# A change to a kernel

A Trainium2 kernel in raw Bass. Each change is traced through the code before it is run; then its result is given, and at the end why.

## The inputs

From the reference program:

~~~python
kernel_name = 'mk_recurrent_d2_jaxref_r4_14fd29'
~~~

The reference program's inputs, by name, type and shape:

~~~text
L0_attn_x: float32 [2, 2048, 256]
L0_attn_Wq: float32 [256, 256]
L0_attn_bq: float32 [256]
L0_attn_Wk: float32 [256, 256]
L0_attn_bk: float32 [256]
L0_attn_Wv: float32 [256, 256]
L0_attn_bv: float32 [256]
L0_attn_Wo: float32 [256, 256]
L0_attn_bo: float32 [256]
L0_attn_layerscale: float32 [256]
L0_ffn_router_weight: float32 [16, 256]
L0_ffn_e_bias: float32 [16]
L0_ffn_gate_w: float32 [16, 128, 256]
L0_ffn_up_w: float32 [16, 128, 256]
L0_ffn_down_w: float32 [16, 256, 128]
L0_ffn_sh_gate_w: float32 [256, 256]
L0_ffn_sh_up_w: float32 [256, 256]
L0_ffn_sh_down_w: float32 [256, 256]
L1_attn_k: float32 [2048, 256]
L1_attn_v: float32 [2048, 256]
L1_ffn_W1: float32 [1024, 256]
L1_ffn_b1: float32 [1024]
L1_ffn_W2: float32 [256, 1024]
L1_ffn_b2: float32 [256]
~~~

## The kernel

This version passes the check below. Parts that the changes do not touch are left out, as marked.

~~~python
from contextlib import ExitStack
import math
import concourse.bass as bass
from concourse import mybir
P = 128
D = 256
KC = D // P
B, S = 2, 2048
T = B * S
TT = T // P
G4 = 4
NCH = TT // G4
CW = G4 * P
E = 16
TOPK, GROUPS, GTOP = 4, 4, 2
ROUTE_SCALE = 2.5
EPG = E // GROUPS
NE = E + 2
IM = 128
NSLOT_T = TOPK * T // P + E
NSLOT = NSLOT_T * P
# ... lines 22 to 25 left out
EPS = 1e-5
# ... lines 27 to 45 left out
def build(nc, a, out):
    with ExitStack() as ctx:
# ... lines 48 to 56 left out
        yg_d = dram("yg_d", [NSLOT, D])
# ... lines 58 to 66 left out
        x_c, s0_c, xn_c, moe_c, x1_c, f_c = (chunks(v) for v in (x_rows, s0_d, xn_d, moe_d, x1_d, f_d))
        out_c = chunks(out.rearrange("b s d -> (b s) d"))
        xn_t, sh_t, moe_t = (v.rearrange("(n p) d -> n p d", p=P) for v in (xn_d, sh_d, moe_d))
# ... lines 70 to 74 left out
        reg_e = sb("reg_e", [P, NE * 512 + NE * D])
# ... lines 76 to 82 left out
        vb = vp
# ... lines 84 to 114 left out
        slot_i = sb("slot_i", [P, TOPK, TT], I32)
# ... lines 116 to 128 left out
        icol = sb("icol", [P, 4, TOPK], I32)
        xin = sb("xin", [P, 2, G4, D])
# ... lines 131 to 140 left out
        xn = reg_w[:, 0:2048].rearrange("p (b m d) -> p b m d", b=2, d=D)
# ... lines 142 to 148 left out
        cross_h = kb1[:, 2048:4096].rearrange("p (b t e) -> p b t e", b=4, e=E)
# ... lines 150 to 156 left out
        YR = 4
        yg = reg_e[:, 9216:9216 + YR * TOPK * D].rearrange("p (r k d) -> p r k d", r=YR, d=D)
        ysh = reg_e[:, 6144:6144 + YR * D].rearrange("p (r d) -> p r d", d=D)
        cres = reg_e[:, 8704:9216].rearrange("p (r d) -> p r d", d=D)
# ... lines 161 to 171 left out
        st_vb = reg_e[:, 9216:9216 + 4096].rearrange("p (n d) -> p n d", d=D)
# ... lines 173 to 192 left out
        bank = ([ctx.enter_context(nc.psum_tensor(f"bank{i}", [P, 512], F32)) for i in range(4)] +
                [sums[:, i * 512:(i + 1) * 512] for i in range(4)])
        s_bank, a_bank = bank[:4], bank[4:]
        x_all = reg_qk[:, :].rearrange("p (n m d) -> p n m d", m=G4, d=D)
        xn4 = [xn[:, 0, :, :], xn[:, 1, :, :], xin[:, 0, :, :], xin[:, 1, :, :]]
# ... lines 198 to 206 left out
        KN = NB // P // 2
# ... lines 208 to 212 left out
        def rows(ap):
            return ap.rearrange("(t p) d -> p t d", p=P)
# ... lines 215 to 220 left out
        def one(ap, n):
            return ap[bass.ds(n, 1)].rearrange("o p m d -> p (o m) d")
        SX = 2 * NCH
        def first_step(c):
            return isinstance(c, int) and c == 0
        def by(eng, n, m, body, head=0, pauses={}):
            for c in range(head):
                body(c, c % m, c // m, True)
            cuts = [head] + [c for c in pauses if c < n - m] + [n - m]
            for lo, hi in zip(cuts, cuts[1:]):
                if lo in pauses:
                    pauses[lo]()
                if hi > lo:
                    with eng.Fori(lo // m, hi // m) as g:
                        for i in range(m):
                            body(m * g + i, i, g, True)
            if n - m in pauses:
                pauses[n - m]()
            for i in range(m):
                body(n - m + i, i, n // m - 1, False)
        CR = 4
        def at(k):
            return k + 1 + CR
        def open_(eng, *sems):
            for q in sems:
                eng.sem_inc(q, CR)
        def gate(eng, waits):
            for q, count in waits:
                eng.wait_ge(q, count)
        ld = {n: sem("ld_" + n) for n in ("qk", "o_v", "rw", "gate_up", "down", "sh", "bank", "w12", "small", "vb")}
# ... lines 251 to 258 left out
        ex = {n: sem("ex_" + n) for n in ("turned", "hi", "lo")}
# ... lines 260 to 318 left out
        xn_st = [sem(f"xn_st{i}") for i in range(2)] + q4_st
        XN0 = 16 * (NCH // 4)
        ln = {n: sem("ln_" + n) for n in ("mv", "ve", "rs", "nmr", "xn", "mm", "hi", "lo")}
# ... lines 322 to 324 left out
        shx = {n: sem("shx_" + n) for n in ("gu", "sig", "t1", "h", "hi", "lo", "dn", "ev")}
        eo_ld = sem("eo_ld")
        pk_made = sem("pk_made")
        col_made, col_seen = sem("col_made"), sem("col_seen")
        rt_col = sem("rt_col")
        cross_made = sem("cross_made")
# ... lines 331 to 333 left out
        rex_st = [sem(f"rex_st{i}") for i in range(2)]
        zero_st = sem("zero_st")
        zero_src = sem("zero_src")
# ... lines 337 to 343 stand in the diff
        sh_ld, SH0 = xr_ld, 16 * (TT // 4)
        y_ld = [sem(f"y_ld{i}") for i in range(YR)]
        cb_step, cb_sig, cb_done = sem("cb_step"), sem("cb_sig"), sem("cb_done")
        cb_st = [sem(f"cb_st{i}") for i in range(2)]
        rt_sel, rt_cnt = sem("rt_sel"), sem("rt_cnt")
        q4 = {n: sem("q4_" + n) for n in ("m2", "x1", "mv", "ve", "rs", "nmr", "xn", "t1", "h1", "l1",
                                         "gm", "nn", "rn", "qs", "t2", "h2", "l2")}
        g_ld = [sem(f"g_ld{i}") for i in range(2)]
        q4_ld = [sem(f"q4_ld{i}") for i in range(2)]
        vb_hi, vb_lo = sem("vb_hi"), sem("vb_lo")
        mixes = []
        mx_first, mx_act, mx_hi, mx_lo, mx_second, mx_read, mx_evac = (
            sem("mx_" + n) for n in ("first", "act", "hi", "lo", "second", "read", "evac"))
        mx_st = [[sem(f"mx_st{n}{i}") for i in range(2)] for n in ("a", "f")]
        class Mix:
# ... lines 359 to 384 left out
            def ch(self, c):
                return self.c0 + c
            def st(self, g):
                return 16 * (self.s0 + g) + 16
        THREE = ((0, 0), (1, 0), (0, 1))
        at_mix = [Mix(S // CW, S // P,
# ... lines 391 to 407 left out
        end_x = [(ln["lo"], at(2 * NCH - 1)), (w_lo, WP_SLOT)]
        end_ex = [(ex["lo"], at(EX_JOBS - 1)), (ex["hi"], at(EX_JOBS - 1))]
        end_pj = [[(pj[n], at((b + 1) * (S // P) - 1)) for n in ("qlo", "vlo")] for b in range(B)]
        end_sc = [(q, 16 * TT) for q in xr_st]
        end_sh = [(shx["ev"], at(SX - 1)), (shx["lo"], at(SX - 1)), (rt_done, 1), (w_lo, W_SLOTS)]
        end_rt = [(rt_done, 2)]
        end_mo = [(rex["ev"], at(NSLOT_T // 2 - 1))] + [(q, 16 * (NSLOT_T // 4) + 16) for q in rex_st]
        end_late = [(tn_made, 2), (kn_step, 3 * KC)]
# ... lines 416 to 423 stand in the diff
        @block.sync
        def _(sp):
            def load(dst, src, name, **how):
                sp.dma_start(dst, src, **how).then_inc(ld[name], 16)
            for q in shx_st + rex_st + cb_st + [q for m in mx_st for q in m]:
                sp.sem_inc(q, 16)
            def load_x_all(c):
                sp.dma_start(x_all[:, c, :, :], x_c[c]).then_inc(x_ld[c], 16)
# ... lines 432 to 434 left out
            load(st_wq, rows(a["L0_attn_Wq"]), "qk")
            load(st_wk, rows(a["L0_attn_Wk"]), "qk")
            load(st_wo, rows(a["L0_attn_Wo"]), "o_v")
            load(st_wv, rows(a["L0_attn_Wv"]), "o_v")
            load_x_all(2)
            load(st_sg, rows(a["L0_ffn_sh_gate_w"]), "sh")
            load(st_su, rows(a["L0_ffn_sh_up_w"]), "sh")
            load(st_sd, rows(a["L0_ffn_sh_down_w"]), "sh")
            for c in range(3, NCH):
# ... lines 444 to 449 stand in the diff
                    load_small(bias3[r:r + 1, n * D:(n + 1) * D], row1(a[name]))
            load_small(bvf[:, :], a["L0_attn_bv"].rearrange("(t p) -> p t", p=P), allow_slow_non_contiguous=True)
            for dst, name in ((eb_b, "L0_ffn_e_bias"), (bo_b, "L0_attn_bo"), (ls_b, "L0_attn_layerscale"),
# ... lines 453 to 461 stand in the diff
                load(st_down[:, :, t, :], a["L0_ffn_down_w"][:, t * P:(t + 1) * P, :].rearrange("e h i -> h e i"),
                     "down")
# ... lines 464 to 474 left out
            def load_xr(c, i, g, more):
                if not first_step(g):
                    sp.wait_ge(xr_st[i], 16 * TOPK * g)
                sp.dma_start(xr[:, i, :], xn_t[bass.ds(c, 1)].rearrange("o p d -> p (o d)")).then_inc(xr_ld[i], 16)
# ... lines 479 to 492 left out
            def load_slots(c, r):
                sp.dma_start(xs[:, r, :, :], one(xg_p, c)).then_inc(rex_ld[r], 16)
# ... lines 495 to 513 left out
            def slots(c, i, g, more):
# ... lines 515 to 517 left out
                sp.dma_start(one(yg_p, c), yres[:, i % 2, :, :]).then_inc(rex_st[i % 2], 16)
# ... lines 519 to 522 left out
            def load_shared(c, i):
                sp.dma_start(ysh[:, i, :], sh_t[bass.ds(c, 1)].rearrange("o p d -> p (o d)")
                             ).then_inc(sh_ld[i], 16)
            for c in range(YR):
                load_shared(c, c)
            def load_parts(n, i):
                sp.dma_start(gin[i], one(moe_c, n)).then_inc(g_ld[i], 16)
                sp.dma_start(sin[i], one(s0_c, n)).then_inc(g_ld[i], 16)
            def load_x(n, i):
                sp.dma_start(xin[:, i, :, :], one(x_c, n)).then_inc(q4_ld[i], 16)
# ... lines 533 to 579 stand in the diff
                    ff_store(c - 1, (c - 1) % 2, None, None)
            def load2(n, i):
                sp.dma_start(gl[i], one(f_c, n)).then_inc(bk_ld[i], 16)
                sp.dma_start(xl[i], one(x1_c, n)).then_inc(bk_ld[i], 16)
            sp.wait_ge(ff_mix.stored[0], ff_mix.st(NCH // 2))
# ... lines 585 to 593 left out
            def out_halves(c, i):
                for h in range(2):
                    sp.wait_ge(bk_mix.evac_done, at(bk_mix.ch(c)) + h)
                    sp.dma_start(out_c[c][:, 2 * h:2 * h + 2, :], fbuf[i][:, 2 * h:2 * h + 2, :]
                                 ).then_inc(bk_mix.stored[i], 16)
# ... lines 599 to 606 left out
            sp.wait_ge(bk_mix.stored[0], bk_mix.st(NCH // 2))
            sp.wait_ge(bk_mix.stored[1], bk_mix.st(NCH // 2) + 16)
        @block.gpsimd
        def _(pool):
            pool.memset(ident[:, :], 0.0).then_inc(ident_zero, 1)
            pool.wait_ge(ident_zero, 1)
            pool.affine_select(out=ident[:, :], in_=ident[:, :], compare_op=ALU.not_equal, fill=1.0, base=0,
                               pattern=[[-1, P]], channel_multiplier=1).then_inc(ready_id, 1)
# ... lines 615 to 617 left out
            pool.affine_select(out=before_h[:, :], in_=before_h[:, :], compare_op=ALU.is_ge, fill=0.0, base=-1,
                               pattern=[[1, P]], channel_multiplier=-1).then_inc(ready_id, 1)
            pool.memset(ones_h[:, :], 1.0).then_inc(ready_id, 1)
# ... lines 621 to 635 stand in the diff
                pool.tensor_tensor(sx_hT[1][:, c2, e % 2, :], sx_hh[:, e % 2, :], sx_hT[0][:, c2, e % 2, :],
                                   ALU.subtract).then_inc(shx["lo"], 1)
            by(pool, SX, 4, shared_lo)
            def scatter_row(c, k):
                at_slot = bass.IndirectOffsetOnAxis(ap=slot_i[:, k, c:c + 1], axis=0)
                pool.indirect_dma_start(out=xg_d, out_offset=at_slot, in_=xr[:, c % 4, :], in_offset=None
                                        ).then_inc(xr_st[c % 4], 16)
            beside = [0, 0] + [1 if t < 4 or t % 2 else 2 for t in range(2, S // P)]
            ROWS_BESIDE = sum(beside)
            def rows_beside(c):
                return range(sum(beside[:c]), sum(beside[:c + 1]))
            def scatter(c):
                pool.wait_ge(xr_ld[c % 4], 16 * (c // 4) + 16)
                pool.tensor_copy(icol[:, c % 4, :], slot_i[:, :, c]).then_inc(col_made, 1)
                pool.wait_ge(col_made, c - ROWS_BESIDE // TOPK + 1)
                pool.sem_inc(col_seen, 1)
                for k in range(TOPK):
                    at_slot = bass.IndirectOffsetOnAxis(ap=icol[:, c % 4, k:k + 1], axis=0)
                    pool.indirect_dma_start(out=xg_d, out_offset=at_slot, in_=xr[:, c % 4, :], in_offset=None
                                            ).then_inc(xr_st[c % 4], 16)
            def gather_row(c, k):
                at_slot = bass.IndirectOffsetOnAxis(ap=slot_i[:, k, c:c + 1], axis=0)
                pool.indirect_dma_start(out=yg[:, c % YR, k, :], out_offset=None, in_=yg_d, in_offset=at_slot
# ... lines 659 to 675 stand in the diff
                for k in range(KC):
                    src = st_k[:, k * KN:(k + 1) * KN, :]
                    pool.tensor_scalar(kn[0][k], src, K_S, None, ALU.mult).then_inc(kn_step, 1)
                    pool.wait_ge(kn_step, 3 * k + 1)
                    pool.tensor_scalar(src, src, K_S, None, ALU.mult).then_inc(kn_step, 1)
                    pool.wait_ge(kn_step, 3 * k + 2)
                    pool.tensor_tensor(kn[1][k], src, kn[0][k], ALU.subtract).then_inc(kn_step, 1)
# ... lines 683 to 702 left out
            for b in range(B):
# ... lines 704 to 707 left out
                def qk_rows(c, i, g, more):
# ... lines 709 to 712 left out
                    if b == 0 and c >= 2:
# ... lines 714 to 716 left out
                        for r in rows_beside(c):
                            if r % TOPK == 0:
                                pool.wait_ge(xr_ld[r // TOPK % 4], 16 * (r // TOPK // 4) + 16)
# ... lines 720 to 729 left out
            def row_powers(c):
                i = c % 2
                pool.wait_ge(q4["ve"], at(c))
                pool.wait_ge(q4["xn"], at(c - 2))
# ... lines 734 to 753 left out
        def _(pe):
# ... lines 755 to 758 left out
            def turn_weights(s):
                if s >= 3:
                    pe.wait_ge(w_lo, s - 2)
                if s == RW:
                    pe.wait_ge(ld["rw"], 16)
                    for k in range(KC):
                        mm = pe.transpose(w_bank(s)[:, k * E:(k + 1) * E], st_rw[:, k * P:(k + 1) * P], ident[0:E, 0:E])
                elif s < WP_SLOT:
                    need, blocks = jobs[s - 1][0:2]
                    pe.wait_ge(ld[need[0]], 16 * {"qk": 2, "o_v": 2, "sh": 3}[need[0]])
# ... lines 769 to 791 left out
            def route(c):
                pe.wait_ge(ln["lo"], at(2 * c + 1))
# ... lines 794 to 948 left out
            def turn_late(c, j):
# ... lines 950 to 953 left out
                flat, lo = (tern_flat, c * (8 * P)) if n == 0 else (kn_flat, ((c + 2) & 3) * (4 * 8 * P) + (n - 1) * 8 * P)
# ... lines 955 to 970 left out
            def attention_loop(m, tile_ready, rows_ready, beside):
                def second(c, j):
# ... lines 973 to 975 left out
                    if j == 0:
                        pe.wait_ge(m.evac_read, at(m.ch(c - 2)))
# ... lines 978 to 995 left out
            def mix(m, at_step=None, tile_ready=None, rows_ready=None, chunk_ready=None, sums_free=None, side=None,
                    head=2, ahead=None):
                def second(c, i, j):
                    k = m.step(c, j)
                    pe.wait_ge(m.lo_done, at(k))
                    if first_step(c) and rows_ready:
                        rows_ready(j)
                    if j == 0:
                        pe.wait_ge(m.evac_read, at(m.ch(c - 2)))
                        if sums_free:
                            sums_free(c)
                    for q in range(G4):
                        for n, (x, y) in enumerate(m.pass2):
                            part = (ah, al)[x]
                            mm = pe.matmul(a_bank[2 * i + q // 2][:, (q % 2) * D:(q % 2 + 1) * D],
                                           part[:, j % 4, q * P:(q + 1) * P], m.second(y, j),
                                           start=(j == 0 and n == 0 and q % 2 == 0),
                                           stop=(j == m.nt - 1 and n == len(m.pass2) - 1 and q % 2 == 1),
                                           skip_group_check=True)
                        if q == 1 and m is bk_mix and isinstance(c, int) and c == NCH - 1 and j == m.nt - 1:
                            mm.then_inc(m.second_done, 1)
                    mm.then_inc(m.second_done, 1)
                def chunk(c, i, g, more):
                    for j in range(m.nt):
                        if j + 2 < m.nt:
                            first(m, c, j + 2, tile_ready, chunk_ready)
                        elif more or i == 0:
                            first(m, c + 1, j + 2 - m.nt, tile_ready, chunk_ready)
                        elif ahead:
                            ahead(j + 2 - m.nt)
                        second(c, i, j)
                        if at_step:
                            at_step(m.nt * c + j)
                        if side:
                            side(c, i, j)
                by(pe, m.nch, 2, chunk, head=head)
# ... lines 1032 to 1034 left out
            for b in range(B):
# ... lines 1036 to 1067 left out
                if b == 0:
                    pe.wait_ge(mx_act, at(at_mix[0].step(S // CW - 1, S // P - 1)))
# ... lines 1070 to 1072 left out
            pe.wait_ge(mx_evac, at(at_mix[1].ch(S // CW - 2)))
            def rows_turned(c):
                pe.wait_ge(q4["l1"], at(2 * c + 1))
            def turn_x(c, b, ps):
                pe.wait_ge(q4["xn"], at(c))
                for m in range(2):
                    for k in range(KC):
                        mm = pe.transpose(ps[:, k * D + m * P:k * D + (m + 1) * P],
                                          xn_rows(c)[:, 2 * b + m, k * P:(k + 1) * P], ident[:, :])
                mm.then_inc(q4["t1"], 1)
# ... lines 1083 to 1089 left out
            def products_read(c):
                if c == 0:
                    pe.wait_ge(gram_lo, 1)
# ... lines 1093 to 1105 stand in the diff
                    elif c + 1 < NCH:
                        pe.wait_ge(q4["l1"], at(2 * (c + 1) + 1))
                    else:
                        pe.wait_ge(q4["l2"], at(2 * (c - 2) + 1))
                    turn_queries(c - 1, j // 2 - 2, s_bank[3])
                gram_products(c, i, j)
            def gram_products(c, i, j):
                if not 2 <= j < 2 + G4:
                    return
                t = j - 2
                if t == 0:
                    pe.wait_ge(mx_read, at(ff_mix.ch(c - 1)))
# ... lines 1118 to 1138 left out
            def beside_bank(c, i, j):
                if first_step(c) and j == 5:
                    pe.wait_ge(mx_read, at(ff_mix.ch(NCH - 1)))
# ... lines 1142 to 1162 left out
        def _(act):
# ... lines 1164 to 1190 left out
            def norm_x(c):
                i = c % 2
                act.wait_ge(ln["nmr"], at(c))
                if c >= 4:
                    act.wait_ge(ln["mm"], at(2 * (c - 4) + 1))
                    act.wait_ge(xn_st[c % 4], 16 * (c // 4))
                for m in range(G4):
                    ins = act.activation(xn4[c % 4][:, m, :], x_all[:, c, m, :], ACT.Identity,
                                         bias=nmr[:, i, m:m + 1], scale=rstd[:, i, m:m + 1])
                    if m % 2:
                        ins.then_inc(ln["xn"], 1)
# ... lines 1202 to 1255 left out
            def routed_experts():
                def rows_hi(c, i):
                    act.wait_ge(rex["xt"], at(c))
                    act.wait_ge(rex["gu"], at(c - 2))
                    copy(xgT[0][:, i, :, :], s_bank[2 + i][:, :].rearrange("p (k c) -> p k c", k=KC), X_S, rex["xh"])
# ... lines 1261 to 1280 left out
            def experts_sigmoid(t, r):
                act.wait_ge(cb_step, TOPK * (t + 1) + CR)
                act.wait_ge(cb_done, at(t - 2))
                act.activation(sgc[:, r, :], cres[:, r, :], ACT.Sigmoid).then_inc(cb_sig, 1)
# ... lines 1285 to 1297 left out
            def store_rows(b, c, i):
                act.wait_ge(mx_evac, at(at_mix[b].ch(c)))
                act.dma_start(one(s0_c, b * (S // CW) + c), at_rows[b][i]).then_inc(at_mix[b].stored[i], 16)
            def attend(m, c, j):
                k = m.step(c, j)
                act.wait_ge(m.first_done, at(k))
                act.wait_ge(m.lo_done, at(k - 2))
                act.activation(att[:, j % 2, :], m.s_ps(j)[0][:, :], m.func,
# ... lines 1306 to 1320 stand in the diff
                            attend(m, c, j)
                        if side:
                            side(c, j)
                by(act, m.nch, 2, chunk, head=m.nch - 2 if m is ff_mix else 2)
                if at_step:
                    for j in range(2 if store == 1 else 4):
                        at_step(m.nch, j)
            shared_expert()
            before = end_sh
            for b in range(B):
# ... lines 1331 to 1345 left out
                def rows_hi(t, i, g, more):
                    if more or i < 2:
                        values_hi(t + 2, i + 2)
                    if not more and i == 2:
                        attend(at_mix[b], 0, 0)
                    if more or i < 3:
                        norm_rows(t + 1, i + 1)
                    if b == 0 and first_step(t):
                        act.wait_ge(rt_done, 2)
                    act.wait_ge(pj["tr"], at(first_t + t))
                    copy(qkT[0][:, :, bass.ds(t * P, P)],
                         qk_ps(i, more)[:, :].rearrange("p (k c) -> p k c", k=2 * KC), X_S, pj["qhi"])
                    if not more and i == 2:
                        attend(at_mix[b], 0, 1)
# ... lines 1360 to 1370 left out
            def norm_x1(c):
                i = c % 2
                act.wait_ge(q4["nmr"], at(c))
                act.wait_ge(q4["nn"], at(2 * (c - 3) + 1))
                act.wait_ge(q4["qs"], at(c - 3))
                for m in range(G4):
                    ins = act.activation(xn_rows(c)[:, m, :], xin[:, i, m, :], ACT.Identity, bias=nmr[:, i, m:m + 1],
                                         scale=rstd[:, i, m:m + 1])
                ins.then_inc(q4["xn"], 1)
            def half_cols(c, b):
                return slice(c * CW + b * D, c * CW + (b + 1) * D)
            def rows_hi(c, b, ps):
                act.wait_ge(q4["t1"], at(2 * c + b))
                copy(xT[0][:, :, half_cols(c, b)], ps[:, :].rearrange("p (k c) -> p k c", k=KC), 1.0, q4["h1"])
            def scale_queries(c):
# ... lines 1386 to 1388 left out
                for m in range(G4):
                    ins = act.activation(qs[:, m, :], xn_rows(c)[:, m, :], ACT.Copy, scale=rn2[:, i, m:m + 1])
                ins.then_inc(q4["qs"], 1)
            def queries_hi(c, b, ps):
# ... lines 1393 to 1399 stand in the diff
                act.wait_ge(mx_second, at(ff_mix.step(c, FF // P - 1)))
                act.wait_ge(ff_mix.stored[i], ff_mix.st(c // 2))
                for h in range(2):
# ... lines 1403 to 1406 left out
                act.wait_ge(mx_read, at(ff_mix.ch(c)))
                act.sem_inc(mx_evac, 1)
# ... lines 1409 to 1420 stand in the diff
                    bank_hi(c)
                elif j == 6 and c:
# ... lines 1423 to 1434 stand in the diff
            attend(bk_mix, 0, 0)
            queries_hi(NCH - 2, 1, s_bank[3])
# ... lines 1437 to 1439 left out
            def last_queries_hi(c, j):
                if first_step(c) and j in (9, 10):
# ... lines 1442 to 1448 left out
        def _(dve):
# ... lines 1450 to 1466 left out
            dve.tensor_reduce(same_e[:, :], ident[:, :].rearrange("p (t e) -> p e t", e=E), AXX, ALU.add
                              ).then_inc(cross_made, 1)
            dve.wait_ge(cross_made, 1)
            dve.tensor_copy(same_eh[:, :], same_e[:, :]).then_inc(cross_made, 1)
            dve.tensor_copy(cross_h.rearrange("p b t e -> p (b t) e"),
                            spread(same_e[:, :].rearrange("p (o e) -> p o e", o=1), 1, 4 * TT)).then_inc(cross_made, 1)
# ... lines 1473 to 1494 left out
            def value_bias():
                dve.wait_ge(ld["small"], 16 * 10)
                for t in range(KC):
                    dve.tensor_scalar(bvt[:, t, :], onesf[:, 0:33], bvf[:, t:t + 1], WQK_S, ALU.mult, ALU.mult
                                      ).then_inc(bv_step, 1)
                dve.wait_ge(bv_step, 2)
# ... lines 1501 to 1518 stand in the diff
                low(dst[1][:, :, cols], banks[b][:, :].rearrange("p (k c) -> p k c", k=KC), scale,
                    dst[0][:, :, cols], done)
            def shifts(c, i, q, per=1):
                dve.wait_ge(q["rs"], at(c))
                dve.wait_ge(q["xn"], at(per * (c - 1) - 1))
# ... lines 1524 to 1543 stand in the diff
                count[0] += 1
                ins.then_inc(rt_step, 1)
                dve.wait_ge(rt_step, count[0])
            def beats(vals, n, beat, xs):
                bt = beat[:, :, :].rearrange("p t (x y) -> p t x y", x=n)
                for x in xs:
                    for lo_, hi_, op in ((0, x, ALU.is_ge), (x + 1, n, ALU.is_gt)):
# ... lines 1551 to 1554 left out
            def routing():
# ... lines 1556 to 1592 left out
                dve.tensor_scalar(sel_h[:, :], erank, TOPK - 0.5, None, ALU.is_lt).then_inc(rt_sel, 1)
# ... lines 1594 to 1641 left out
                dve.tensor_copy(slot_i[:, :, :], slot_f.rearrange("p (k t) -> p k t", k=TOPK)).then_inc(rt_done, 1)
# ... lines 1643 to 1708 left out
            def experts_silu(t, r):
                dve.wait_ge(cb_sig, at(t))
                dve.tensor_tensor(cres[:, r, :], cres[:, r, :], sgc[:, r, :], ALU.mult).then_inc(cb_done, 1)
            def combine(c, j):
# ... lines 1713 to 1719 left out
                dve.wait_ge(y_ld[y], 16 * TOPK * turn + 16 * TOPK)
                dve.wait_ge(cb_st[r], 16 * pair + 16)
                acc = ysh[:, y, :]
                for k in range(TOPK):
                    last = k == TOPK - 1
                    dve.scalar_tensor_tensor(
                        out=cres[:, r, :] if last else acc, in0=yg[:, y, k, :],
                        scalar=w4[:, k, bass.ds(t, 1)], in1=acc, op0=ALU.mult, op1=ALU.add).then_inc(cb_step, 1)
                    if not last:
                        dve.wait_ge(cb_step, TOPK * t + k + 1 + CR)
# ... lines 1730 to 1737 left out
            def mix(m, evac, at_chunk=None, at_step=None, ahead_of_last=None, side=None, bias=None):
                def split(c, j):
                    split_step(m, c, j)
                def chunk(c, i, g, more):
                    for j in range(2, m.nt):
                        if j == 3 and bias:
                            bias(c, i, g)
                        if j == 7 and at_chunk:
                            at_chunk(c, i, g)
                        split(c, j)
                        if at_step:
                            at_step(c, j)
                        if side:
                            side(c, j)
                    if more or i == 0:
                        for j in range(2):
                            split(c + 1, j)
                            if at_step:
                                at_step(c + 1, j)
                            if side:
                                side(c + 1, j)
                    if ahead_of_last and not more and i == 1:
                        ahead_of_last()
                    if evac:
                        dve.wait_ge(m.second_done, at(m.step(c, m.nt - 1)))
                        dve.wait_ge(m.stored[i], m.st(g))
                        evac(m, c, i)
                for j in range(2):
                    if m is ff_mix:
                        split(0, j)
                        side(0, j)
                    if at_step:
                        at_step(0, j)
                by(dve, m.nch, 2, chunk, head=m.nch - 2 if m is ff_mix else 2 if side or at_step is expert_lo else 0)
# ... lines 1772 to 1779 left out
            def expert_lo(c, j):
                k = S // P * c + j
                n = EX_AT.get(k - 2)
                if n is not None:
                    hi, lo = ex_job(n)[2]
# ... lines 1785 to 1794 left out
            def evac_attention(m, c, i):
# ... lines 1796 to 1801 left out
                dve.wait_ge(m.evac_read, at(m.ch(c)))
# ... lines 1803 to 1805 left out
                ins.then_inc(m.evac_done, 1)
            def add_up(c, ms=range(G4)):
                i = c % 2
                dve.wait_ge(q4["m2"], at(c))
                dve.wait_ge(q4_ld[i], 16 * (c // 2) + 16)
                rows_ = slice(ms[0], ms[-1] + 1)
                ins = dve.tensor_tensor(xin[:, i, rows_, :], xin[:, i, rows_, :], gin[i][:, rows_, :], ALU.add)
                if G4 - 1 in ms:
                    ins.then_inc(q4["x1"], 1)
            def row_stats(c, ms=range(G4)):
                i = c % 2
                dve.wait_ge(q4["x1"], at(c))
                for m in ms:
                    dve.bn_stats(stat[:, i, m, :], xin[:, i, m, :])
            def row_moments2(c):
                i = c % 2
                dve.drain()
                for m in range(G4):
                    ins = dve.bn_aggr(mv[:, i, m, :], stat[:, i, m, :])
                ins.then_inc(q4["mv"], 1)
# ... lines 1826 to 1850 stand in the diff
                first_t = b * (S // P)
                gate(dve, before)
                if b == 1:
                    gate(dve, end_late)
                def row_moments(t, i):
                    dve.wait_ge(pj["mm"], at(first_t + t))
                    dve.wait_ge(pj["qkn"], at(first_t + t - 2))
                    moments(lambda m: s_bank[i % 4][:, m * D:(m + 1) * D], 2, i % 2, first_t + t, pj, EPS * QK_PS * QK_PS)
# ... lines 1859 to 1881 left out
                by(dve, S // P, 4, rows_lo)
                gate(dve, end_pj[b])
                if b == 0:
                    dve.wait_ge(zero_st, 16 * ZERO_DMAS)
# ... lines 1886 to 1892 stand in the diff
                    before = []
            def rows_lo2(c, b, ps):
                cols = slice(c * CW + b * D, c * CW + (b + 1) * D)
                dve.wait_ge(q4["h1"], at(2 * c + b))
                low(xT[1][:, :, cols], ps[:, :].rearrange("p (k c) -> p k c", k=KC), 1.0, xT[0][:, :, cols], q4["l1"])
            def queries_lo(c, b, ps):
                cols = slice(c * CW + b * D, c * CW + (b + 1) * D)
# ... lines 1900 to 1912 left out
            def bank_lo(c):
                dve.wait_ge(vb_hi, at(c))
                low(vb[1][:, c * VB_N:(c + 1) * VB_N, :], st_vb[:, c * VB_N:(c + 1) * VB_N, :], K_S,
                    vb[0][:, c * VB_N:(c + 1) * VB_N, :], vb_lo)
# ... lines 1917 to 1924 stand in the diff
                    if j == 0:
                        add_up(c + 2)
                    elif j in (1, 3):
                        row_stats(c + 2, range(j - 1, j + 1))
                    elif j == 4:
                        row_moments2(c + 2)
                    elif j == 6:
                        shifts(c + 2, c % 2, q4)
                if j in (5, 7):
# ... lines 1934 to 1952 stand in the diff
            split_step(bk_mix, 0, 1)
            def last_queries_lo(c, j):
                if first_step(c) and j in (10, 11):
                    queries_lo(NCH - 1, j - 10, a_bank[j - 8])
            def add_bias2(c, i, g):
                dve.wait_ge(bk_ld[i], X0 + 32 * g + 32)
                dve.tensor_tensor(gl[i], gl[i], spread(b2_b[:, :].rearrange("p (o d) -> p o d", o=1), 1, G4), ALU.add
# ... lines 1960 to 1964 left out
            def evac_bank(m, c, i):
                dve.wait_ge(bk_silu, at(c))
                if isinstance(c, int) and c == NCH - 1:
                    for h in range(2):
# ... lines 1969 to 1973 left out
                        dve.wait_ge(m.evac_read, at(m.ch(c)) + h)
                        dve.tensor_tensor(fbuf[i][:, m2, :], gl[i][:, m2, :], xl[i][:, m2, :], ALU.add
                                          ).then_inc(m.evac_done, 1)
# ... lines 1977 to 1982 left out
                dve.wait_ge(m.evac_read, at(m.ch(c)))
                dve.tensor_tensor(fbuf[i], gl[i], xl[i], ALU.add).then_inc(m.evac_done, 1)
# ... lines 1985 to 2004 left out
~~~

## The check

Each version is built for the chip and then run in the instruction-level simulator with its race detector on. The run must end, and the outputs must be finite and agree with the reference within bounds. A version can fail by a data race, a semaphore race, a deadlock, NaN or inf, wrong values, a read of memory that it has not written, or a refusal by the build. The simulator fills memory that was never written with NaN and refuses most reads of bytes that still belong to an earlier tile.

## Change 1, to the kernel above

~~~diff
--- before.py
+++ after.py
@@ -337,7 +337,7 @@
         ZN = 2048
         ZERO_DMAS = NSLOT * D // P // ZN
         at_rows = [[zeros[:, i * 1024:(i + 1) * 1024].rearrange("p (m d) -> p m d", d=D) for i in range(2)],
-                   [xin[:, i, :, :] for i in range(2)]]
+                   [reg_e[:, lo:lo + 1024].rearrange("p (m d) -> p m d", d=D) for lo in (4608, 7168)]]
         xg_flat = xg_d.rearrange("(p r) d -> p (r d)", p=P)
         xr_ld = [sem(f"xr_ld{i}") for i in range(4)]
         xr_st = [sem(f"xr_st{i}") for i in range(4)]
@@ -416,8 +416,6 @@
         VB_N = NB // P // NCH
         def qk_ps(i, more):
             return s_bank[3] if i == 3 and not more else a_bank[i % 2]
-        def x_steps(c):
-            return (2, 4) if c == 0 else (0, 2)
         gram_ps = sums[:, 0:1024].rearrange("p (k c) -> p k c", k=KC)[:, :, 0:D]
         def end_mix(m):
             return [(m.evac_done, at(m.ch(m.nch - 1)))] + [(q, m.st(m.nch // 2)) for q in m.stored]
@@ -444,6 +442,11 @@
                 load_x_all(c)
             def load_small(dst, src, **how):
                 sp.dma_start(dst, src, **how).then_inc(ld["small"], 16)
+            def rows_away(c):
+                sp.wait_ge(ln["xn"], at(2 * c + 1))
+                sp.dma_start(xn_c[c], xn4[c % 4]).then_inc(xn_st[c % 4], 16)
+            for c in range(2):
+                rows_away(c)
             sp.wait_ge(consts, 1)
             for n, name in enumerate(("L0_attn_bq", "L0_attn_bk")):
                 for r in (0, 32):
@@ -453,9 +456,8 @@
                               (b2_b, "L1_ffn_b2")):
                 load_small(dst[:, :], spread(row1(a[name]), 0, P))
             load_small(b1c[:, :], a["L1_ffn_b1"].rearrange("(t p) -> p t", p=P), allow_slow_non_contiguous=True)
-            for c in range(NCH):
-                sp.wait_ge(ln["xn"], at(2 * c + 1))
-                sp.dma_start(xn_c[c], xn4[c % 4]).then_inc(xn_st[c % 4], 16)
+            for c in range(2, NCH):
+                rows_away(c)
             load(st_gate, a["L0_ffn_gate_w"].rearrange("e i d -> i e d"), "gate_up")
             load(st_up, a["L0_ffn_up_w"].rearrange("e i d -> i e d"), "gate_up")
             for t in range(KC):
@@ -533,47 +535,47 @@
             def first_parts():
                 for i in range(2):
                     sp.wait_ge(cb_st[i], 16 * G4 + 16)
-                for i in range(2):
-                    load_parts(i, i)
-            def first_x(i):
-                sp.wait_ge(at_mix[1].stored[i], at_mix[1].st(S // CW // 2))
-                load_x(i, i)
-            def combined(c, i, g, more):
-                if isinstance(c, int) and c == TT - 1:
-                    first_x(1)
-                sp.wait_ge(cb_done, at(c))
-                sp.dma_start(moe_t[bass.ds(c, 1)].rearrange("o p d -> p (o d)"), cres[:, i % 2, :]
-                             ).then_inc(cb_st[i % 2], 16)
-                if more:
-                    load_shared(c + YR, i)
-            by(sp, TT, YR, combined, pauses={3 * YR: first_parts})
-            sp.dma_start(st_vb, rows(a["L1_attn_v"])).then_inc(ld["vb"], 16)
-            for i in range(2):
-                sp.wait_ge(cb_st[i], 16 * (TT // 2) + 16)
-            gate(sp, end_mix(at_mix[1]))
-            def store_mix(m, dst_c, base, res):
-                def store(c, i, g, more):
-                    sp.wait_ge(m.evac_done, at(m.ch(c)))
-                    sp.dma_start(one(dst_c, base + c), res(i)).then_inc(m.stored[i], 16)
-                return store
+                load_parts(0, 0)
             def x1_out(c):
                 i = c % 2
                 sp.wait_ge(q4["x1"], at(c))
                 sp.dma_start(one(x1_c, c), xin[:, i, :, :]).then_inc(q4_st[i], 16)
                 if c + 2 < NCH:
                     load_parts(c + 2, i)
+            pieces = {2 * YR: first_parts, 3 * YR: lambda: load_x(0, 0), 4 * YR: lambda: load_parts(1, 1),
+                      5 * YR: lambda: load_x(1, 1), 6 * YR: lambda: x1_out(0)}
+            def combined(c, i, g, more):
+                sp.wait_ge(cb_done, at(c))
+                sp.dma_start(moe_t[bass.ds(c, 1)].rearrange("o p d -> p (o d)"), cres[:, i % 2, :]
+                             ).then_inc(cb_st[i % 2], 16)
+                if more:
+                    load_shared(c + YR, i)
+            by(sp, TT, YR, combined, pauses=pieces)
+            def load_vb(c):
+                sp.dma_start(st_vb[:, c * VB_N:(c + 1) * VB_N, :], rows(a["L1_attn_v"])[:, c * VB_N:(c + 1) * VB_N, :]
+                             ).then_inc(ld["vb"], 16)
+            def store_mix(m, dst_c, base, res):
+                def store(c, i, g, more):
+                    sp.wait_ge(m.evac_done, at(m.ch(c)))
+                    sp.dma_start(one(dst_c, base + c), res(i)).then_inc(m.stored[i], 16)
+                return store
             def next_x(c):
                 i = c % 2
                 sp.wait_ge(q4["xn"], at(c - 2))
                 sp.wait_ge(q4_st[i], XN0 + 16 * (c // 2))
                 load_x(c, i)
             ff_store = store_mix(ff_mix, f_c, 0, lambda i: ff_out[i])
-            x1_out(0)
             next_x(2)
             x1_out(1)
+            load_vb(0)
+            for i in range(2):
+                sp.wait_ge(cb_st[i], 16 * (TT // 2) + 16)
+            gate(sp, end_mix(at_mix[1]))
             for c in range(NCH):
                 if c + 3 < NCH:
                     next_x(c + 3)
+                if c + 1 < NCH:
+                    load_vb(c + 1)
                 if c + 2 < NCH:
                     x1_out(c + 2)
                 if c:
@@ -621,15 +623,16 @@
             pool.iota(tile_no[:, :], pattern=[[P, 2]], base=0, channel_multiplier=1).then_inc(ready_id, 1)
             pool.wait_ge(ready_id, 5)
             pool.memset(zeros, 0.0).then_inc(zero_src, 1)
-            pool.wait_ge(cross_made, 3)
-            pool.affine_select(out=cross_h, in_=cross_h, compare_op=ALU.is_ge, fill=0.0, base=-1,
-                               pattern=[[-P, 4], [E, TT], [0, E]], channel_multiplier=-1).then_inc(cross_made, 1)
             open_(pool, shx["lo"], ln["rs"], q4["m2"], q4["rs"], q4["rn"], pj["rs"])
             def ln_rows(c, i, g, more):
                 pool.wait_ge(ln["ve"], at(c))
                 pool.wait_ge(ln["xn"], at(2 * (c - 2) + 1))
                 pool.tensor_tensor(rstd[:, i, :], ve[:, i, :], mhalf[:, :], ALU.pow).then_inc(ln["rs"], 1)
             by(pool, NCH, 2, ln_rows)
+            pool.wait_ge(cross_made, 3)
+            pool.wait_ge(ln["lo"], at(2 * NCH - 1))
+            pool.affine_select(out=cross_h, in_=cross_h, compare_op=ALU.is_ge, fill=0.0, base=-1,
+                               pattern=[[-P, 4], [E, TT], [0, E]], channel_multiplier=-1).then_inc(cross_made, 1)
             def shared_lo(s, e, g, more):
                 c2 = e // 2
                 pool.wait_ge(shx["hi"], at(s))
@@ -659,17 +662,8 @@
                                         ).then_inc(y_ld[c % YR], 16)
             def gather(c):
                 pool.wait_ge(cb_step, TOPK * (c - YR + 1) + CR)
-                if c % 2:
-                    for k in range(TOPK):
-                        gather_row(c, k)
-                    return
-                pool.tensor_copy(icol[:, c % 4, :], slot_i[:, :, c]).then_inc(col_made, 1)
-                pool.wait_ge(col_made, TT - ROWS_BESIDE // TOPK + c // 2 - YR // 2 + 1)
-                pool.sem_inc(col_seen, 1)
                 for k in range(TOPK):
-                    at_slot = bass.IndirectOffsetOnAxis(ap=icol[:, c % 4, k:k + 1], axis=0)
-                    pool.indirect_dma_start(out=yg[:, c % YR, k, :], out_offset=None, in_=yg_d, in_offset=at_slot
-                                            ).then_inc(y_ld[c % YR], 16)
+                    gather_row(c, k)
             def second_round():
                 gate(pool, end_mix(at_mix[0]))
                 pool.wait_ge(ld["bank"], 16 * 8)
@@ -1093,13 +1087,12 @@
                 else:
                     pe.wait_ge(q4["nn"], at(2 * (c - 1) + 1))
             def beside_ff(c, i, j):
-                turns = x_steps(c)
-                if j in turns and c + 1 < NCH:
-                    if j == turns[1]:
+                if j in (0, 2) and c + 1 < NCH:
+                    if j:
                         pe.wait_ge(q4["l1"], at(2 * (c + 1)))
                     else:
                         pe.wait_ge(q4["l1"] if c < 2 else q4["l2"], at(1 if c < 2 else 2 * (c - 2) + 1))
-                    turn_x(c + 1, turns.index(j), s_bank[3])
+                    turn_x(c + 1, j // 2, s_bank[3])
                 if j in (4, 6) and c:
                     if j == 6:
                         pe.wait_ge(q4["l2"], at(2 * (c - 1)))
@@ -1306,15 +1299,11 @@
                                bias=m.bias(j) if m.bias else 0.0, scale=m.scale).then_inc(m.act_done, 1)
             def mix(m, at_chunk=None, store=None, at_step=None, side=None):
                 def chunk(c, i, g, more):
-                    last_att = store == 1 and c == m.nch - 1
                     for j in range(m.nt):
                         if j == 6 and at_chunk:
                             at_chunk(c, i, g)
-                        if j == (4 if last_att else 6) and store is not None and not first_step(c):
+                        if j == 6 and store is not None and not first_step(c):
                             store_rows(store, c - 1, 1 - i)
-                        if j == 7 and last_att:
-                            act.wait_ge(m.stored[0], m.st(m.nch // 2))
-                            act.dma_start(xin[:, 0, :, :], x_c[0]).then_inc(q4_ld[0], 16)
                         if at_step:
                             at_step(c, j)
                         if m is ff_mix or not first_step(c) or j >= 2:
@@ -1393,7 +1382,7 @@
                 act.wait_ge(q4["t2"], at(2 * c + b))
                 copy(qsT[0][:, :, half_cols(c, b)], ps[:, :].rearrange("p (k c) -> p k c", k=KC), 1.0, q4["h2"])
             def bank_hi(c):
-                act.wait_ge(ld["vb"], 16)
+                act.wait_ge(ld["vb"], 16 * (c + 1))
                 copy(vb[0][:, c * VB_N:(c + 1) * VB_N, :], st_vb[:, c * VB_N:(c + 1) * VB_N, :], K_S, vb_hi)
             def ff_rows(c):
                 i = c % 2
@@ -1409,12 +1398,10 @@
             def side(c, j):
                 if j == 0 and c > 1:
                     queries_hi(c - 2, 1, s_bank[3])
-                elif j == 0 and c == 0:
-                    norm_x1(1)
                 elif j == 1 and c:
                     ff_rows(c - 1)
-                elif j - 2 in x_steps(c) and c + 1 < NCH:
-                    rows_hi(c + 1, x_steps(c).index(j - 2), s_bank[3])
+                elif j in (2, 4) and c + 1 < NCH:
+                    rows_hi(c + 1, j // 2 - 1, s_bank[3])
                 elif j == 3 and c:
                     scale_queries(c - 1)
                 elif j == 5:
@@ -1423,12 +1410,15 @@
                     queries_hi(c - 1, 0, s_bank[3])
                 elif j == 7 and c + 2 < NCH:
                     norm_x1(c + 2)
+            act.wait_ge(at_mix[1].stored[0], at_mix[1].st(S // CW // 2))
             norm_x1(0)
             store_rows(1, S // CW - 1, 1)
             for b in range(2):
                 rows_hi(0, b, s_bank[2 + b])
             sigmoid_step(S // CW, 2)
             act.activation(thr[:, 0:1], onesf[:, 0:1], ACT.Gelu)
+            act.wait_ge(at_mix[1].stored[1], at_mix[1].st(S // CW // 2))
+            norm_x1(1)
             act.wait_ge(gram_mm, 1)
             copy(gram[0][:, :, :], gram_ps, GRAM_S / (K_S * K_S), gram_hi)
             mix(ff_mix, side=side)
@@ -1501,18 +1491,20 @@
                 dve.tensor_copy(bvc[0][:, :, :], bvt[:, :, :]).then_inc(bv_step, 1)
                 dve.wait_ge(bv_step, 3)
                 low(bvc[1][:, :, :], bvt[:, :, :], 1.0, bvc[0][:, :, :], bv_step)
-            def moments(src, n, i, c, q, eps):
+            def moments(src, n, i, c, q, eps, between=None):
                 for m in range(n):
                     dve.bn_stats(stat[:, i, m, :], src(m))
+                if between:
+                    between()
                 dve.drain()
                 for m in range(n):
                     ins = dve.bn_aggr(mv[:, i, m, :], stat[:, i, m, :])
                 ins.then_inc(q["mv"], 1)
                 dve.wait_ge(q["mv"], at(c))
                 dve.tensor_scalar(ve[:, i, 0:n], mv[:, i, 0:n, 1], eps, None, ALU.add).then_inc(q["ve"], 1)
-            def x_moments(c):
+            def x_moments(c, between=None):
                 dve.wait_ge(x_ld[c], 16)
-                moments(lambda m: x_all[:, c, m, :], G4, c % 2, c, ln, EPS)
+                moments(lambda m: x_all[:, c, m, :], G4, c % 2, c, ln, EPS, between)
             def low_of(c, i, b, banks, dst, scale, his, done):
                 dve.wait_ge(his, at(2 * c + b))
                 cols = bass.ds(c * CW + b * D, D)
@@ -1524,20 +1516,21 @@
                 dve.scalar_tensor_tensor(out=nmr[:, i, :], in0=mv[:, i, :, 0], scalar=-1.0, in1=rstd[:, i, :],
                                          op0=ALU.mult, op1=ALU.mult).then_inc(q["nmr"], 1)
             x_moments(0)
-            x_moments(1)
-            shifts(0, 0, ln, 2)
+            x_moments(1, lambda: shifts(0, 0, ln, 2))
+            shifts(1, 1, ln, 2)
+            x_moments(2)
             for c in range(NCH):
                 i = c % 2
-                if c < NCH - 1:
-                    shifts(c + 1, 1 - i, ln, 2)
-                if c < NCH - 2:
-                    x_moments(c + 2)
                 for b in range(2):
                     low_of(c, i, b, s_bank[2 * i:2 * i + 2], xT, X_S, ln["hi"], ln["lo"])
+                    if b == 0 and c < NCH - 2:
+                        shifts(c + 2, i, ln, 2)
                 if c == 4:
                     value_bias()
                 for s in slots_of[c]:
                     weights_lo(s)
+                if c < NCH - 3:
+                    x_moments(c + 3)
             gate(dve, end_x)
             count = [0]
             def step(ins):
@@ -1826,25 +1819,31 @@
                 dve.wait_ge(q4["mv"], at(c))
                 dve.tensor_scalar(ve[:, i, :], mv[:, i, :, 1], EPS, 1.0 / (X_S * X_S), ALU.add, ALU.mult
                                   ).then_inc(q4["ve"], 1)
-            def gated_rows(c, m):
+            def gated_row(c, m):
                 dve.wait_ge(g_ld[c], 32)
                 ins = dve.tensor_tensor(gin[c][:, m, :], gin[c][:, m, :], sin[c][:, m, :], ALU.mult)
                 if m == G4 - 1:
                     ins.then_inc(q4["m2"], 1)
+            first_rows = ([lambda m=m: gated_row(0, m) for m in range(G4)] +
+                          [lambda m=m: add_up(0, [m]) for m in range(G4)] +
+                          [lambda m=m: row_stats(0, [m]) for m in range(G4)] +
+                          [lambda m=m: gated_row(1, m) for m in range(G4)] +
+                          [lambda m=m: add_up(1, [m]) for m in range(G4)])
+            ROWS_AT = {S // P + 8 + 2 * n: n for n in range(len(first_rows))}
             def combine_and_first_rows(c, j):
-                if (c, j) == (S // CW - 1, S // P - 1):
+                if isinstance(c, int) and S // P * c + j == S // CW * (S // P) - 1:
                     return
                 combine(c, j)
-                if c == S // CW - 2 and j % 2 == 0:
-                    gated_rows(j // 2 // G4, j // 2 % G4)
-                elif c == S // CW - 1 and j in (10, 12):
-                    add_up(0, range(j - 10, j - 8))
-                elif c == S // CW - 1 and j == 14:
-                    row_stats(0, range(2))
-            def first_moments():
-                row_stats(0, range(2, G4))
-                row_moments2(0)
-                shifts(0, 0, q4)
+                if isinstance(c, int) and S // P * c + j in ROWS_AT:
+                    n = ROWS_AT[S // P * c + j]
+                    first_rows[n]()
+                    if n == 11:
+                        row_moments2(0)
+                    elif n == 18:
+                        shifts(0, 0, q4)
+            def second_moments():
+                row_stats(1)
+                row_moments2(1)
             shared_expert()
             before = end_sh
             for b in range(B):
@@ -1886,7 +1885,7 @@
                 if b == 0:
                     mix(at_mix[b], evac_attention, at_step=expert_lo, ahead_of_last=first_slot)
                 else:
-                    mix(at_mix[b], evac_attention, at_step=combine_and_first_rows, ahead_of_last=first_moments)
+                    mix(at_mix[b], evac_attention, at_step=combine_and_first_rows, ahead_of_last=second_moments)
                 before = end_mix(at_mix[b])
                 if b == 0:
                     routed_experts()
@@ -1917,8 +1916,8 @@
             def side(c, j):
                 if j == 0 and c > 1:
                     queries_lo(c - 2, 1, s_bank[3])
-                if j - 2 in x_steps(c) and c + 1 < NCH:
-                    rows_lo2(c + 1, x_steps(c).index(j - 2), s_bank[3])
+                if j in (2, 4) and c + 1 < NCH:
+                    rows_lo2(c + 1, j // 2 - 1, s_bank[3])
                 if j == 6 and c:
                     queries_lo(c - 1, 0, s_bank[3])
                 if c + 2 < NCH:
@@ -1934,19 +1933,16 @@
                     norms(c, j // 2 - 2)
                 if j == 7:
                     bank_lo(c)
+            shifts(1, 1, q4)
             combine(S // CW - 1, S // P - 1)
             for b in range(2):
                 rows_lo2(0, b, s_bank[2 + b])
             experts_silu(TT - 1, (TT - 1) % 2)
-            add_up(1)
-            row_stats(1)
-            row_moments2(1)
             dve.wait_ge(gram_hi, 1)
             low(gram[1][:, :, :], gram_ps, GRAM_S / (K_S * K_S), gram[0][:, :, :], gram_lo)
             gate(dve, before)
             for i in range(2):
                 dve.wait_ge(cb_st[i], 16 * (TT // 2) + 16)
-            shifts(1, 1, q4)
             mix(ff_mix, None, side=side)
             split_step(bk_mix, 0, 0)
             queries_lo(NCH - 2, 1, s_bank[3])
~~~

### Trace

1. Hunks in order.
- `at_rows[1]` moves from `xin` to `reg_e` columns 4608 and 7168.
- `x_steps` goes.
- SP: `rows_away(0)` and `rows_away(1)` move before the small loads.
- SP: `first_parts`, the x loads and `x1_out(0)` become pauses in the combine loop. The single load of `st_vb` becomes eight `load_vb(c)`, all on `ld["vb"]`.
- Pool: the `cross_h` select moves after `ln_rows`; `gather` drops `icol`.
- PE: `beside_ff` turns at j 0 and 2 for every c.
- ACT: the x load and early store go; `bank_hi` waits `16 * (c + 1)`; `norm_x1(0)` and `norm_x1(1)` wait on stores.
- DVE: `x_moments`/`shifts` are reordered; first-row work moves into `ROWS_AT`; `second_moments` and `shifts(1, 1, q4)` move.

2. Constants: T = 4096, TT = 32, NCH = 8, S // P = 16, S // CW = 4. `reg_e` holds 18*512 + 18*256 = 13824 columns. The new row buffers are 4608..5631 and 7168..8191. `ysh` is 6144..7167, `cres` 8704..9215, `yg` 9216..13311. None of these overlap. The layouts in lines 161 to 171 are left out, so `gin`, `sin` and `xn_rows` cannot be compared. The new ACT waits on `stored[0]` and `stored[1]` before `norm_x1` are at least consistent with an alias there.

3. Do the moved `rows_away` calls hang SP? `rows_away(1)` needs `ln["xn"]` at(3), from `norm_x(1)`. That needs `nmr` 1, and for c < 4 nothing more in the printed lines. The x loads for all chunks were issued before it. `ld["small"]` is first awaited by DVE in `value_bias` at c == 4, after `shifts(1, 1, ln, 2)`. No cycle shows.

4. DVE normalisation order. `x_moments` runs for 0, 1, 2, then c+3 for c = 0..4, giving 3..7. `shifts` runs for 0, 1, then c+2 for c = 0..5, giving 2..7. Each is done once. Is `ve[:, 0]` overwritten by `x_moments(2)` before Pool reads it? `shifts(0)` already waited for `rs` at(0), so the read is done. For c = 0, `x_moments(3)` follows `shifts(1)`, which waited for `rs` at(1). `shifts(c + 2)` waits for `xn` at(2c+1), so ACT has used the old `nmr`. All closed.

5. Pool's select waits for `ln["lo"]` at(15), after all eight `rs` are issued, so the chain feeding it can progress. Gather: the `icol` route and its `col_made` counts vanish together; `scatter` still increments and waits by its own formula, beginning at c = ROWS_BESIDE // TOPK. `slot_i` is written once, before `rt_done`.

6. Combine pauses on SP: 8, 12, 16, 20, 24, each a multiple of 4 and below 28, so `by` runs each. At 8, `cb_st[i]` must reach 16*4+16 = 80, four stores each plus the opening 16: tiles 0..7 have landed. This serves `load_parts(0, 0)` and, at 16, `load_parts(1, 1)`.

7. `x1_out(0)` at SP 24 also runs `load_parts(2, 0)`, reading tiles 8..11 of `moe_d`. Are those stores awaited? SP itself waited only to tile 7. However `q4["x1"]` at(0) comes from entry n = 7, DVE step 24 + 14 = 38. DVE's `combine` waits `cb_st[r], 16 * pair + 16` before each accumulation. Assuming two steps per tile (the mapping is left out), step 38 lies past tile 17, whose waits cover stores of tiles up to about 15. The x1 wait carries that order to SP. `gin[0]` and `sin[0]` were last read before that increment.

8. Does SP at 24 hang on step 38? It needs DVE to reach about tile 19, whose `ysh` load was issued at SP tile 15. Gathers are Pool's. No cycle. `ROWS_AT` covers 24..62 with 20 entries; step 63 returns early and tile 31 is combined afterwards. `second_moments` then follows n = 19 at step 62. `shifts(0, 0, q4)` at step 60 needs `row_powers(0)` from Pool; its last gather needs tile 27 only. Pool's lines between are left out.

9. PE at ff chunk 0, j = 0: `turn_x(1, 0)` waits `l1` at(1), so bank 3 is freed by `rows_lo2(0, 1)`, and `xn` at(1), which `norm_x1(1)` raises before ACT's mix. ACT's and DVE's matching work is at j = 2 and 4, like later chunks. `norm_x1(1)` needs `shifts(1, 1, q4)`, now issued before the last combine. ACT's `stored[1]` wait follows `store_rows(1, 3, 1)` in its own order. Closed.

10. `st_vb` occupies 9216..13311, the same bytes as `yg`. `load_vb(0)` follows the whole combine loop, whose last trip waited `cb_done` at(31). DVE has read every `yg` row by then. No data overlap here.

11. Now `ld["vb"]` itself. Writer: `load_vb(0)` after `x1_out(1)`, then `load_vb(c + 1)` in the NCH loop. Waiter: `act.wait_ge(ld["vb"], 16 * (c + 1))`. Can `load_vb(1)` be in flight beside `load_vb(0)`? Between them SP waits for `cb_st` (combine stores), `end_mix(at_mix[1])`, and `next_x(3)`: `q4["xn"]` at(1) and `q4_st[1]` at XN0 + 16. These concern `norm_x1(1)` and the store of `x1_out(1)`. None concerns load 0 of `st_vb`. ACT's `bank_hi(0)` sits at j = 5 of chunk 0, after `norm_x1(1)`, so it does not hold `load_vb(1)` back either.

12. Thus `wait_ge(ld["vb"], 16)` can be met by a mixture of increments from loads 0 and 1. The Trainium skill's DMA page states exactly this hazard: a DMA's 16 increments come from engines finishing independently, and two DMAs in flight on one semaphore can pass a wait before the first has fully landed. It also says completion is not FIFO per issuing engine. Being issued on one SP queue does not close it.

13. A middle trip: `load_vb(2)` comes after `next_x(4)`, which needs `xn` at(2), from `norm_x1(2)` at chunk 0, j = 7. Contrast: `ld["qk"]`, `ld["small"]` and `ld["bank"]` are awaited only at totals, and `x_ld[c]` has one semaphore per chunk. Before the change `ld["vb"]` had one DMA and one value.

14. Weighing: orderings in steps 3 to 10 close as far as lines are printed. The wait for 16 on a semaphore shared by in-flight DMAs has no closing line. The consequence could also be a read of an unlanded `st_vb` piece, but the mixed wait is the cause and is reported at the semaphore. Forecast: a semaphore race on `ld["vb"]`, first at `bank_hi(0)`; the remaining doubt is whether the detector flags it.

Verdict before the run: it fails with a semaphore race (chance of passing: 18 in 100).

### Result

The version failed with a semaphore race.

~~~text
SemaphoreRace: Activation (I-13458) waits for semaphore $109 ld_vb >= 16, which can be met by SP (I-674) (incremented it to 16) and also by SP (I-683) (incremented it to 32): on hardware the wait may pass after either.
~~~

## Trying a fix

Steps 11 and 12 found this fault: `bank_hi(0)` is Activation's wait for `ld_vb >= 16`, SP's increment to 16 is `load_vb(0)` and that to 32 is `load_vb(1)`. Each load must follow its predecessor's landing; this also covers step 13's later pieces without more semaphores.

~~~diff
--- before.py
+++ after.py
@@ -553,4 +553,6 @@
             by(sp, TT, YR, combined, pauses=pieces)
             def load_vb(c):
+                if c:
+                    sp.wait_ge(ld["vb"], 16 * c)
                 sp.dma_start(st_vb[:, c * VB_N:(c + 1) * VB_N, :], rows(a["L1_attn_v"])[:, c * VB_N:(c + 1) * VB_N, :]
                              ).then_inc(ld["vb"], 16)
~~~

Before `load_vb(c)` is issued, the count has reached `16 * c`, so its increment is ordered after all that `bank_hi(c - 1)` counts, and each piece has landed when its wait passes. The new waits rest only on loads SP already issued, so they add no cycle and no semaphore. The remaining risk is a second fault hidden by the first, in the moved row buffers or first-row work, whose layouts are partly left out. Chance of passing: 72 in 100.

The patched version passed the check.

The run confirms that waiting for `16 * c` before each later load clears the race and exposes no second fault; it was not a chip run. The patch cures the fault and keeps the eight pieces. It gives up overlap between successive `st_vb` loads, and SP's later stores in a trip also queue behind the wait. "Each load must follow its predecessor's landing" is too strong: a semaphore for each piece would also serve.

## Why change 1 failed

The deciding rule is the one that step 12 takes from the Trainium skill's DMA page: increments come from engines that finish independently, so a count below the total proves that the pieces it counts have landed only if every later piece's increments are ordered after the wait, or after the increments that the wait counts. Before the change one load and one awaited value protected these lines. A chip could let `bank_hi` copy rows of `st_vb` that have not landed; the page reports such stale reads on trn2.

The trace in hindsight. Steps 11 and 12 decided it, and they hold. Step 1 is loose on `first_parts`: it was already a pause, at `3 * YR`, and moves to `2 * YR`.

The recount agrees: `yg` ends at 13311, the `cb_st` wait is 80, `ROWS_AT` runs from 24 to 62, and `next_x(3)` waits for `q4["xn"]` at(1). The message names only the wait for 16. Step 13's "awaited only at totals" for `ld["bank"]` rests on left-out loads, and step 7's two steps per tile is an assumption.

The result settles step 14's doubt whether the detector flags the wait. The patched version keeps every other part of the change, so the remaining orderings pass the simulator.

To carry over. When one DMA is split into pieces that keep its semaphore, check each wait below the final total: unless each later piece's increments are ordered after that wait, or after the increments that it counts, they can help to meet it. Waiting for each piece before the next is issued is one way to order them; a semaphore for each piece avoids the mixture altogether.
